# A change to a kernel

A Trainium2 kernel in raw Bass. Each change is traced through the code before it is run; then its result is given, and at the end why.

## The inputs

The reference program's inputs, by name, type and shape:

~~~text
L0_attn_a_x: float32 [8, 512, 1024]
L0_attn_a_wq_w: float32 [1024, 1024]
L0_attn_a_wq_b: float32 [1024]
L0_attn_a_wk_w: float32 [32, 1024]
L0_attn_a_wk_b: float32 [32]
L0_attn_a_wv_w: float32 [32, 1024]
L0_attn_a_wv_b: float32 [32]
L0_attn_a_wo_w: float32 [1024, 1024]
L0_attn_a_wo_b: float32 [1024]
L0_attn_b_w_down: float32 [128, 1024]
L0_attn_b_b_down: float32 [128]
L0_attn_b_w_up: float32 [1024, 128]
L0_attn_b_b_up: float32 [1024]
L0_attn_b_gate1: float32 []
L0_attn_b_hy_in_w: float32 [552, 128]
L0_attn_b_hy_conv_w: float32 [288, 1, 7]
L0_attn_b_hy_conv_b: float32 [288]
L0_attn_b_hy_dt_bias: float32 [4]
L0_attn_b_hy_A_log: float32 [4]
L0_attn_b_hy_D: float32 [4]
L0_attn_b_hy_fcD_w: float32 [4, 256]
L0_attn_b_hy_norm_w: float32 [256]
L0_attn_b_hy_out_w: float32 [128, 256]
L0_ffn_W_base: float32 [1024, 1024]
L0_ffn_b_base: float32 [1024]
L0_ffn_enc0: float32 [32, 1024]
L0_ffn_enc1: float32 [8, 1024]
L0_ffn_coefs0: float32 [3, 1024, 32]
L0_ffn_coefs1: float32 [3, 1024, 8]
L0_ffn_mask0: bool [3, 1024, 32]
L0_ffn_mask1: bool [3, 1024, 8]
~~~

## The kernel

This version passes the check below. Parts that the changes do not touch are left out, as marked.

~~~python
from contextlib import ExitStack
import concourse.bass as bass
from concourse import mybir
P = 128
EPS = 1e-5
ALU = mybir.AluOpType
ACT = mybir.ActivationFunctionType
AX = mybir.AxisListType
F32 = mybir.dt.float32
F32R = mybir.dt.float32r
BF16 = mybir.dt.bfloat16
U8 = mybir.dt.uint8
def attention_program(nc, x, wq_t, wkv_t, wo_t, bq, bkv, kv_scale, bo, ident, ident_b, causal_b, wq_split, x1):
    BATCH, T, D = x.shape
    HEAD = wkv_t.shape[1] // 4
    TILES, CH = T // P, D // P
    GROUPS, GH = D // P, P // HEAD
    HALF = 512
# ... lines 19 to 29 left out
    with ExitStack() as ctx:
        def sb(name, shape, dt=F32):
            return ctx.enter_context(nc.sbuf_tensor(name, shape, dt))
        def sem(name):
            return ctx.enter_context(nc.semaphore(name))
# ... lines 35 to 48 left out
        ones = sb("ones", [P, HEAD])
# ... lines 50 to 54 left out
        var_eps, inv_std, neg_half = sb("var_eps", [P, TILES]), sb("inv_std", [P, TILES]), sb("neg_half", [P, 1])
# ... lines 56 to 59 left out
        ps = ctx.enter_context(nc.psum_tensor("ps_attn", [P, 8, HALF], F32))
# ... lines 61 to 80 left out
        def moments(dve, b, t):
# ... lines 82 to 177 left out
        with nc.Block(no_gpsimd_drain=True) as block:
# ... lines 179 to 281 left out
            def _(pool):
# ... lines 283 to 292 left out
                def add_bias(b, n):
# ... lines 294 to 297 left out
                    rows = xr[:, n, :].rearrange("p (i m) -> p i m", i=2)
# ... lines 299 to 318 left out
            def _(act):
# ... lines 320 to 324 left out
                def copy_rows(G):
# ... lines 326 to 328 left out
                    nc.scalar.copy(top_rows[:, :], ps[0:GH * TILES, MISC, 0:P]).then_inc(top_rows_done, 1)
# ... lines 330 to 347 left out
                def finish_high(G):
# ... lines 349 to 351 left out
                    nc.scalar.copy(at_hi[:, G % GROUPS, :], att[:, G % 2, :]).then_inc(ohi_done, 1)
                def kv_out(b):
# ... lines 354 to 357 left out
                    nc.scalar.activation(kvf[:, :], ps[:, MISC, :], ACT.Identity, bias=bkv_scaled[:, :],
                                         scale=kvs_sb[:, :]).then_inc(kv_done, 1)
# ... lines 360 to 366 left out
                def wo_high(c):
# ... lines 368 to 370 left out
                    nc.scalar.copy(wo_part(wo_hi, c).rearrange("p a m -> p (a m)"), bo_rows[:, :]).then_inc(wohi_done, 1)
# ... lines 372 to 404 left out
            def _(dve):
                def x_low(b, t):
                    for h, bank in enumerate((PROJ, MISC)):
                        dve.wait_ge(xhi_done, 2 * (TILES * b + t) + h + 1)
                        cols = (slice(None), slice(4 * h, 4 * h + 4), slice(t * P, (t + 1) * P))
                        nc.vector.tensor_tensor(xn_lo[cols], ps[:, bank, :].rearrange("p (c t) -> p c t", t=P),
                                                xn_hi[cols].bitcast(F32), ALU.subtract).then_inc(xlo_done, 1)
# ... lines 412 to 422 left out
                def invert(G, part):
# ... lines 424 to 427 left out
                    cols = slice(part * P, (part + 1) * P)
                    nc.vector.reciprocal(att[:, G % 2, cols], ps[:, DEN, cols]).then_inc(inv_done, 1)
                def divide(G):
                    dve.wait_ge(inv_done, TILES * (G + 1))
                    nc.vector.tensor_tensor(att[:, G % 2, :], ps[:, AV, :], att[:, G % 2, :], ALU.mult).then_inc(att_done, 1)
# ... lines 433 to 448 left out
                def add_residual(b, run):
                    for t in range(TILES):
# ... lines 451 to 453 left out
                        half = xr[:, n, (t % 2) * HALF:(t % 2 + 1) * HALF]
                        nc.vector.tensor_tensor(half, ps[:, (PROJ, MISC)[t % 2], :], half, ALU.add).then_inc(y_added, 1)
# ... lines 456 to 505 left out
            def _(pe):
# ... lines 507 to 510 left out
                def q_part(G, chunks):
                    for c in chunks:
# ... lines 513 to 523 left out
                        mm = split_product(ps[:, PROJ, :], wq_hi[:, G % 2, c, :], wq_lo[:, G % 2, c, :], xn_hi[:, c, :], xn_lo[:, c, :],
                                           c == 0, c == CH - 1)
                        if c == CH - 1:
                            mm.then_inc(q_ready, 1)
                def transposes(b, t):
                    n = TILES * b + t
                    pe.wait_ge(xn_done, n + 1)
                    for h, bank in enumerate((PROJ, MISC)):
# ... lines 532 to 537 left out
                        for c in range(4):
                            mm = nc.tensor.transpose(ps[:, bank, c * P:(c + 1) * P],
                                                     xr[:, t, (4 * h + c) * P:(4 * h + c + 1) * P], ident_f)
                        mm.then_inc(xt_ready, 1)
                def kv_part(b, chunks):
                    for c in chunks:
                        if c == 0:
                            pe.wait_ge(xlo_done, 2 * TILES * (b + 1))
                        mm = split_product(ps[:, MISC, :], wkv_hi[:, c, :], wkv_lo[:, c, :], xn_hi[:, c, :], xn_lo[:, c, :],
                                           c == 0, c == CH - 1)
                        if c == CH - 1:
                            mm.then_inc(kv_ready, 1)
                def values(b):
                    pe.wait_ge(kv_done, b + 1)
                    for k in range(TILES):
                        mm = nc.tensor.transpose(ps[:, MISC, k * HEAD:(k + 1) * HEAD], kvf[3 * HEAD:4 * HEAD, k * P:(k + 1) * P],
                                                 ident_r[3 * HEAD:4 * HEAD, 3 * HEAD:4 * HEAD].bitcast(F32))
                    mm.then_inc(vt_ready, 1)
# ... lines 556 to 586 left out
                def turned_scores(G, u):
# ... lines 588 to 594 left out
                    for m, j in enumerate(heads):
                        mm = nc.tensor.matmul(ps[:, ST0 + n % 2, m * width:(m + 1) * width], k_stack[:, b % 2, k * P:(k + 1) * P],
                                              q_stack[:, G % 3, j, k * P:T], start=(m == 0), stop=(m == len(heads) - 1))
                    mm.then_inc(st_ready, 1)
                def weigh(G, blocks, last):
                    for k in blocks:
                        for bank, side in ((AV, v_sb[:, (G // GROUPS) % 2, k, :]), (DEN, ones[:, :])):
                            for j in range(GH):
                                mm = nc.tensor.matmul(ps[j * HEAD:(j + 1) * HEAD, bank, k * P:T], side, pt[k][:, j, :],
                                                      start=(k == 0), stop=(k == TILES - 1))
                    mm.then_inc(last, 1)
# ... lines 606 to 613 left out
                def output(b, run):
# ... lines 615 to 623 left out
                    for t in range(TILES):
# ... lines 625 to 630 left out
                        tok = slice(t * P, (t + 1) * P)
                        for c in range(CH):
                            mm = split_product(ps[:, (PROJ, MISC)[t % 2], :], at_hi[:, c, tok], at_lo[:, c, tok], w_hi[:, c, :],
                                               w_lo[:, c, :], c == 0, c == CH - 1)
                        mm.then_inc(y_ready, 1)
# ... lines 636 to 673 left out
def mixer_program(nc, x1, w, c, out):
    L, T, D = x1.shape
    PB = P // L
    TILES = 4
    STEPS = T // (PB * TILES)
    CH = D // P
    HALF = 512
    COLS = TILES * P
    DM = 128
    DIN, NH, DST, TAPS = 2 * DM, 4, 16, 7
    HD = DIN // NH
    C_ROW = 32
    RANK = w["enc"].shape[0]
    EXPERTS = w["coefs"].shape[2]
# ... lines 688 to 691 left out
    ORDER = [
        ("up", 0), ("add_up", 0), ("turn", (2, 3)), ("moments", (3, 0)), ("up", 1), ("add_up", 1), ("norm", (3, 0)), ("down", (2, 2)),
        ("up", 2), ("add_up", 2), ("turn", (3, 0)), ("up", 3), ("moments", (3, 1)), ("add_up", 3), ("norm", (3, 1)),
        ("gemm", (3, 0), 0), ("add", (3, 0), 0), ("turn", (3, 1)), ("h_in", 0), ("gemm", (3, 0), 1), ("h_conv", 0, 0),
        ("moments", (3, 2)), ("add", (3, 0), 1), ("norm", (3, 2)), ("gemm", (3, 1), 0), ("turn", (3, 2)), ("h_conv", 0, 1),
# ... lines 697 to 711 stand in the diff
        def sb(name, shape, dt=F32):
            return ctx.enter_context(nc.sbuf_tensor("m_" + name, shape, dt))
        def sem(name):
            return ctx.enter_context(nc.semaphore("m_" + name))
        w_hi, w_lo = sb("w_hi", [P, CH, D], F32R), sb("w_lo", [P, CH, D], F32R)
        wd_hi, wd_lo = sb("wd_hi", [P, CH, DM], F32R), sb("wd_lo", [P, CH, DM], F32R)
        xs = sb("xs", [P, 2, TILES, D])
        xn = sb("xn", [P, 2, D])
        xt_hi, xt_lo = sb("xt_hi", [P, CH, 3, P], F32R), sb("xt_lo", [P, CH, 3, P], F32R)
        stats, mean_var = sb("stats", [P, 2, 2, 6]), sb("mean_var", [P, 2, 2])
        var_eps, inv_std, neg_half = sb("var_eps", [P, 2]), sb("inv_std", [P, 2]), sb("neg_half", [P, TILES])
        h_mid, h_pair, feat = sb("h_mid", [P, 2, COLS]), sb("h_pair", [P, 2, COLS]), sb("feat", [P, 4, COLS])
# ... lines 724 to 730 stand in the diff
        dt_reach = sb("dt_reach", [P, TILES, 2 * NH, L])
        decay = sb("decay", [P, 2, TILES, NH, L])
        dt_mask = sb("dt_mask", [P, 2, TILES, NH, L])
# ... lines 734 to 746 stand in the diff
        def dft(n):
            return dft_pairs[n // 2][:, n % 2, :]
        def base(n):
            return base_pairs[n // 2][:, n % 2, :]
        mask, wsum = sb("mask", [P, CH, EXPERTS, RANK], U8), sb("wsum", [P, CH, RANK])
        names = ["up_t", "base_b", "up_b", "down_b", "gate", "wx_t", "wbc_t", "wz_t", "wdt_t", "conv_w", "conv_b", "dt_b",
                 "a_log", "d_row", "fcd_t", "norm_w", "wout_t"]
        par = {n: sb("p_" + n, list(w[n].shape)) for n in names}
        con = {n: sb("c_" + n, list(a.shape)) for n, a in c.items() if n != "dft_t"}
        a_row, wout, alpha, keep, skip = (sb("a_row", [P, 2 * NH]), sb("wout", [P, 2, DM]), sb("alpha", [P, 1]),
                                          sb("keep", [P, 1]), sb("skip", [P, 1]))
        ps = ctx.enter_context(nc.psum_tensor("ps_mixer", [P, 8, HALF], F32))
        late = ["base_b", "up_b", "up_t"]
        PARAMS, LATE = (len(names) - len(late) + len(con) + 1) * DMA, len(late) * DMA
# ... lines 761 to 765 left out
        setup, small, gate_exp, a_exp = sem("setup"), sem("small"), sem("gate_exp"), sem("a_exp")
# ... lines 767 to 776 left out
        dt_step, nabs_done, sp_exp, sp_inv, sp_step, sp_done, reach_done = (
            sem("dt_step"), sem("nabs_done"), sem("sp_exp"), sem("sp_inv"), sem("sp_step"), sem("sp_done"),
            sem("reach_done"))
        xf_done, bc_done, z_ready, z_done, xtok_ready, xtok_done = (sem("xf_done"), sem("bc_done"), sem("z_ready"),
                                                                    sem("z_done"), sem("xtok_ready"), sem("xtok_done"))
# ... lines 782 to 791 stand in the diff
            name, what = stage[0], stage[1]
            if isinstance(what, tuple):
                kind, t = what
                return turn - 1 if kind == 3 else turn if stage in (("turn", (2, 3)), ("down", (2, 2))) else turn + 1
            return turn - 1 if name in ("up", "add_up") else turn
        plan = [(stage[0], block_of(turn, stage), *stage[1:]) for turn in range(-1, STEPS + 1) for stage in ORDER
                if 0 <= block_of(turn, stage) < STEPS]
        head = [("moments", 0, (1, 0)), ("norm", 0, (1, 0)), ("moments", 0, (1, 1)), ("norm", 0, (1, 1)), ("basis", 0, None),
                ("turn", 0, (1, 0)), ("turn", 0, (1, 1)), ("weights", 0, None)]
        plan = head + [stage for stage in plan if stage not in head]
        events = [(i, *what) for name, i, what, *_ in plan if name == "turn"]
# ... lines 803 to 815 left out
        with nc.Block(no_gpsimd_drain=True) as block:
            @block.sync
            def _(sp):
# ... lines 819 to 825 left out
                def rows(matrix, k):
# ... lines 827 to 829 left out
                for k in range(CH // 2):
                    sp.dma_start(dft_pairs[k], rows(c["dft_t"], k)).then_inc(pair_in[k], DMA)
# ... lines 832 to 834 left out
                for k in range(CH // 2):
# ... lines 836 to 839 left out
                    sp.dma_start(base_pairs[k], rows(w["base_t"], k)).then_inc(pair_in[k], DMA)
                sp.dma_start(down_raw, w["down_t"]).then_inc(down_in, DMA)
                for n in late:
                    sp.dma_start(par[n][:], w[n]).then_inc(late_in, DMA)
# ... lines 844 to 855 left out
            def _(pool):
                def inv_sqrt(e):
                    pool.wait_ge(mv_done, e + 1)
                    s = slice(e % 2, e % 2 + 1)
                    nc.gpsimd.tensor_scalar(var_eps[:, s], mean_var[:, e % 2, 1:2], EPS, None, ALU.add).then_inc(eps_done, 1)
                    pool.wait_ge(eps_done, e + 1)
                    nc.gpsimd.tensor_tensor(inv_std[:, s], var_eps[:, s], neg_half[:, 0:1], ALU.pow).then_inc(std_done, 1)
                def post(e):
# ... lines 864 to 868 left out
                    if kind == 2:
                        for cols in pieces:
                            nc.gpsimd.tensor_tensor(stream[:, cols], stream[:, cols], xn[:, e % 2, cols], ALU.add).then_inc(up_bias, 1)
                        pool.wait_ge(up_bias, PIECES * (kind2.index(e) + 1))
                    b = par["up_b"] if kind == 2 else par["base_b"]
                    for cols in pieces:
                        nc.gpsimd.tensor_tensor(stream[:, cols], stream[:, cols], b[:, cols], ALU.add).then_inc(post_done, 1)
                def softplus(q):
# ... lines 877 to 883 left out
                    then(nc.gpsimd.tensor_tensor(s, y, t, ALU.mult))
                    then(nc.gpsimd.tensor_tensor(s2, s, s, ALU.mult))
                    then(nc.gpsimd.tensor_scalar(t, s2, 1.0 / 13, 1.0 / 11, ALU.mult, ALU.add))
                    for n in (9, 7, 5, 3, 1):
                        then(nc.gpsimd.tensor_tensor(t, t, s2, ALU.mult))
# ... lines 889 to 901 stand in the diff
                        pool.wait_ge(h_new, 2 * i)
# ... lines 903 to 909 stand in the diff
                        inv_sqrt(event(i, what))
                    elif name == "turn":
# ... lines 912 to 918 stand in the diff
            @block.scalar
            def _(act):
                def x_high(e):
                    for h in range(2):
                        act.wait_ge(xt_ready, 2 * e + h + 1)
                        nc.scalar.copy(xt_hi[:, 4 * h:4 * h + 4, e % 3, :],
                                       ps[:, XT0 + h, :].rearrange("p (c t) -> p c t", t=P)).then_inc(xhi_done, 1)
                def gelu(e):
# ... lines 927 to 930 left out
                    for n in range(2):
                        place = int((e + n) % 3 > (e + 1 - n) % 3)
                        nc.scalar.activation(h_mid[:, i % 2, (t + n) * P:(t + n + 1) * P], ps[:, DOWN, place * P:(place + 1) * P], ACT.Gelu,
                                             bias=par["down_b"][:, :]).then_inc(h_done, 1)
                def h_in(q):
                    for m in range(3):
                        rows = slice(0, P if m < 2 else C_ROW + DST)
                        act.wait_ge(xbc_ready, 3 * q + m + 1)
                        nc.scalar.activation(conv[rows, m, :], ps[rows, 4 + m, :], ACT.Identity, bias=par["conv_b"][rows, m:m + 1],
                                             scale=par["conv_w"][rows, m, TAPS - 1:TAPS]).then_inc(tap0_done, 1)
                    act.wait_ge(nabs_done, q + 1)
                    nc.scalar.activation(dt_tmp[:, :, :], dt_tmp[:, :, :], ACT.Exp).then_inc(sp_exp, 1)
                def h_gates(q):
                    for m in range(2):
                        act.wait_ge(taps_done, 3 * (TAPS - 1) * q + 3 * (TAPS - 2) + m + 1)
                        nc.scalar.activation(conv[:, m, :], conv[:, m, :], ACT.Silu).then_inc(xf_done, 1)
                    act.wait_ge(taps_done, 3 * (TAPS - 1) * (q + 1))
                    nc.scalar.activation(b_feat, b_feat, ACT.Silu).then_inc(bc_done, 1)
# ... lines 949 to 974 stand in the diff
                        nc.scalar.copy(h_next[:, :], ps[:, 6, :]).then_inc(h_new, 1)
                def weights():
                    for n in range(CH):
                        act.wait_ge(sum_done, n + 1)
                        nc.scalar.copy(w_hi[:, n, :], base(n)).then_inc(whi_done, 1)
                    act.wait_ge(down_in, DMA)
                    nc.scalar.copy(wd_hi[:, :, :], down_raw.rearrange("p (c m) -> p c m", c=CH)).then_inc(whi_done, 1)
                for n in con:
                    act.dma_start(con[n][:], c[n]).then_inc(params_in, DMA)
                act.dma_start(enc, w["enc"]).then_inc(params_in, DMA)
                for n in names:
                    if n not in late:
                        act.dma_start(par[n][:], w[n]).then_inc(params_in, DMA)
# ... lines 988 to 994 stand in the diff
                    elif name == "turn":
                        x_high(event(i, what))
                    elif name == "down":
                        gelu(event(i, what))
                    elif name in hydra:
                        hydra[name](2 * i + what)
            @block.vector
            def _(dve):
                def moments(e):
# ... lines 1004 to 1006 left out
                    elif kind == 2:
# ... lines 1008 to 1014 left out
                def norm(e):
# ... lines 1016 to 1022 left out
                    nc.vector.tensor_scalar(xn[:, e % 2, :], stream_of(e), mean_var[:, e % 2, 0:1], inv_std[:, e % 2:e % 2 + 1],
                                            ALU.subtract, ALU.mult).then_inc(xn_done, 1)
# ... lines 1025 to 1030 left out
                def add(e, h):
# ... lines 1032 to 1034 left out
                    half = stream_of(e)[:, h * HALF:(h + 1) * HALF]
                    nc.vector.tensor_tensor(half, ps[:, Y0 + h, :], half, ALU.add).then_inc(y_added, 1)
                def add_up(i, t):
                    if t == 0:
                        dve.wait_ge(post_done, PIECES * (event(i, (2, TILES - 1)) + 1))
                    for h in range(2):
                        dve.wait_ge(up_ready, 2 * (TILES * i + t) + h + 1)
                        half = xs[:, i % 2, t, h * HALF:(h + 1) * HALF]
                        nc.vector.tensor_tensor(half, ps[:, UP0 + h, :], half, ALU.add).then_inc(up_added, 1)
                def h_in(q):
                    dve.wait_ge(dt_ready, TILES * (q + 1))
                    nc.vector.tensor_tensor(dt_raw[:, :, :], ps[:, 7, 0:TILES * 2 * NH].rearrange("p (t n) -> p t n", t=TILES),
                                            par["dt_b"][:, None, :].to_broadcast([P, TILES, 2 * NH]), ALU.add).then_inc(dt_step, 1)
# ... lines 1048 to 1050 left out
                def h_conv(q, part):
                    taps = 3 * (TAPS - 1) * q
                    for j in range(1, 4) if part == 0 else range(4, TAPS):
                        for m in range(3):
# ... lines 1055 to 1058 left out
                            rows = slice(0, P if m < 2 else C_ROW + DST)
                            acc = conv[rows, m, :].rearrange("p (t n) -> p t n", t=TILES)[:, :, j * PB:P]
                            nc.vector.scalar_tensor_tensor(
                                acc, ps[rows, 4 + m, :].rearrange("p (t n) -> p t n", t=TILES)[:, :, 0:P - j * PB],
                                par["conv_w"][rows, m, TAPS - 1 - j:TAPS - j], acc, ALU.mult, ALU.add).then_inc(taps_done, 1)
# ... lines 1064 to 1069 left out
                def h_gates(q):
# ... lines 1071 to 1076 left out
                    nc.vector.tensor_tensor(dta[:, :, :], dt[:, :, :], a_row[:, None, :].to_broadcast([P, TILES, 2 * NH]),
                                            ALU.mult).then_inc(dt_step, 1)
                    dve.wait_ge(dt_step, 4 * q + 4)
                    nc.vector.tensor_tensor(dt_reach[:, :, :, :], dta[:, :, :, None].to_broadcast([P, TILES, 2 * NH, L]),
                                            con["reach"][:, None, :, :].to_broadcast([P, TILES, 2 * NH, L]),
                                            ALU.mult).then_inc(reach_done, 1)
                    for d in range(2):
                        nc.vector.tensor_tensor(dt_mask[:, d, :, :, :],
                                                dt[:, :, d * NH:(d + 1) * NH, None].to_broadcast([P, TILES, NH, L]),
                                                con["side"][:, d, None, None, :].to_broadcast([P, TILES, NH, L]),
                                                ALU.mult).then_inc(w_step, 1)
                def h_turn(q):
# ... lines 1089 to 1092 left out
                def h_weight(q):
# ... lines 1094 to 1096 left out
                    nc.vector.tensor_tensor(cb_fw[:, :, PB:P], cb_ps[:, :, 0:cut],
                                            con["before"][:, None, PB:P].to_broadcast([P, TILES, cut]), ALU.mult).then_inc(cb_step, 1)
                    nc.vector.tensor_tensor(cb[:, :, 0:cut], cb_ps[:, :, PB:P],
                                            con["after"][:, None, 0:cut].to_broadcast([P, TILES, cut]), ALU.mult).then_inc(cb_step, 1)
                    nc.vector.tensor_copy(cb[:, :, cut:P], con["ident"][:, None, cut:P].to_broadcast([P, TILES, PB])).then_inc(cb_step, 1)
# ... lines 1102 to 1104 left out
                    nc.vector.tensor_tensor(cb[:, :, 0:cut], cb[:, :, 0:cut],
                                            con["ident"][:, None, 0:cut].to_broadcast([P, TILES, cut]), ALU.add).then_inc(cb_done, 1)
                    dve.wait_ge(decay_ready, q + 1)
                    dve.wait_ge(decay_done, q + 1)
                    nc.vector.tensor_tensor(d_term[:, :, :], ps[:, 5, 256:256 + TILES * NH].rearrange("p (t h) -> p t h", t=TILES),
                                            par["d_row"][:, None, :].to_broadcast([P, TILES, NH]), ALU.add).then_inc(w_step, 1)
                    nc.vector.tensor_tensor(decay[:, :, :, :, :].rearrange("p d t h l -> p (d t h l)"),
                                            decay[:, :, :, :, :].rearrange("p d t h l -> p (d t h l)"),
                                            dt_mask[:, :, :, :, :].rearrange("p d t h l -> p (d t h l)"), ALU.mult).then_inc(w_step, 1)
                    dve.wait_ge(w_step, 6 * q + 4)
                    nc.vector.tensor_tensor(d_diag[:, :, :, :], d_term[:, :, :, None].to_broadcast([P, TILES, NH, L]),
                                            con["same"][:, None, None, :].to_broadcast([P, TILES, NH, L]), ALU.mult).then_inc(w_step, 1)
                    nc.vector.tensor_tensor(weight[:, :, :, :], decay[:, 0, :, :, :], decay[:, 1, :, :, :], ALU.add).then_inc(w_step, 1)
                    dve.wait_ge(w_step, 6 * q + 6)
                    nc.vector.tensor_tensor(weight[:, :, :, :], weight[:, :, :, :], d_diag[:, :, :, :], ALU.add).then_inc(w_done, 1)
# ... lines 1120 to 1142 stand in the diff
                        dve.wait_ge(skip_done, i + 1)
                        nc.vector.scalar_tensor_tensor(h_last[:, :], ps[:, 6, :], keep[:, :], h_skip[:, :], ALU.mult,
                                                       ALU.add).then_inc(h_new, 1)
                def mix_coefs():
                    dve.wait_ge(coefs_in, 2 * DMA)
                    nc.vector.tensor_tensor(coef[:, :, :, :], coef[:, :, :, :], mask[:, :, :, :], ALU.mult).then_inc(wsum_step, 1)
                    dve.wait_ge(wsum_step, 1)
                    nc.vector.tensor_tensor(wsum[:, :, :], coef[:, :, 0, :], coef[:, :, 1, :], ALU.add).then_inc(wsum_step, 1)
                    for n in range(2, EXPERTS):
                        dve.wait_ge(wsum_step, n)
                        nc.vector.tensor_tensor(wsum[:, :, :], wsum[:, :, :], coef[:, :, n, :], ALU.add).then_inc(
# ... lines 1154 to 1160 stand in the diff
                    nc.vector.reciprocal(alpha[:, :], keep[:, :]).then_inc(small, 1)
                    dve.wait_ge(small, 2)
                    nc.vector.tensor_scalar(keep[:, :], alpha[:, :], -1.0, 1.0, ALU.mult, ALU.add).then_inc(small, 1)
                    nc.vector.tensor_scalar(skip[:, :], alpha[:, :], 1.0, None, ALU.add).then_inc(small, 1)
                    dve.wait_ge(a_exp, 1)
                    nc.vector.tensor_scalar(a_row[:, :], a_row[:, :], -1.0, None, ALU.mult).then_inc(small, 1)
                    for k in range(2):
                        nc.vector.tensor_scalar(wout[:, k, :], par["wout_t"][:, k, :], par["norm_w"][:, k:k + 1], None,
                                                ALU.mult).then_inc(small, 1)
                def basis_out():
                    dve.wait_ge(basis_ready, 2)
                    nc.vector.tensor_copy(basis.rearrange("r (h n) -> r h n", h=2), ps[0:RANK, 0:2, :]).then_inc(basis_done, 1)
                def weight_low(n):
# ... lines 1174 to 1176 left out
                    else:
                        nc.vector.tensor_tensor(wd_lo[:, :, :], down_raw.rearrange("p (c m) -> p c m", c=CH),
                                                wd_hi[:, :, :].bitcast(F32), ALU.subtract).then_inc(wlo_done, 1)
                def weights():
                    for n in range(CH):
                        dve.wait_ge(pair_in[n // 2], 2 * DMA)
                        dve.wait_ge(delta_ready, 2 * (n + 1))
                        nc.vector.scalar_tensor_tensor(base(n).rearrange("p (h n) -> p h n", h=2),
                                                       ps[:, 4 + 2 * (n % 2):6 + 2 * (n % 2), :], SCALING,
                                                       base(n).rearrange("p (h n) -> p h n", h=2), ALU.mult, ALU.add
                                                       ).then_inc(sum_done, 1)
                        if n:
                            weight_low(n - 1)
# ... lines 1190 to 1196 stand in the diff
                        basis_out()
                    elif name == "weights":
                        weights()
                    elif name == "moments":
                        moments(event(i, what))
                    elif name == "norm":
                        norm(event(i, what))
                    elif name == "turn":
                        x_low(event(i, what))
                    elif name == "add":
                        add(event(i, what), *part)
                    elif name == "add_up":
                        add_up(i, what)
                    elif name == "h_conv":
                        h_conv(2 * i + what, *part)
# ... lines 1212 to 1216 left out
            def _(pe):
                def transposes(e):
                    pe.wait_ge(xn_done, e + 1)
                    for h in range(2):
                        if e:
                            pe.wait_ge(xlo_done, 2 * (e - 1) + h + 1)
                        for k in range(4):
                            mm = nc.tensor.transpose(ps[:, XT0 + h, k * P:(k + 1) * P],
                                                     xn[:, e % 2, (4 * h + k) * P:(4 * h + k + 1) * P], con["ident"][:, :])
                        mm.then_inc(xt_ready, 1)
# ... lines 1227 to 1230 left out
                def gemm(e, h):
# ... lines 1232 to 1238 left out
                    cols = slice(h * HALF, (h + 1) * HALF)
                    for k in range(CH):
                        if g == 0 and h == 0:
                            pe.wait_ge(wlo_done, k + 1)
                        mm = split_product(ps[:, Y0 + h, :], xt_hi[:, k, s, :], xt_lo[:, k, s, :], w_hi[:, k, cols],
                                           w_lo[:, k, cols], k == 0, k == CH - 1)
                    mm.then_inc(y_ready, 1)
                def down(e):
                    n, cols = kind2.index(e), turned_pair(e)
# ... lines 1248 to 1253 left out
                    for k in range(CH):
                        mm = split_product(ps[:, DOWN, 0:2 * P], wd_hi[:, k, :], wd_lo[:, k, :], xt_hi[:, k, cols, :],
                                           xt_lo[:, k, cols, :], k == 0, k == CH - 1)
                    mm.then_inc(down_ready, 1)
                def up(i, t):
                    if i == 0 and t == 0:
                        pe.wait_ge(late_in, LATE)
                    pe.wait_ge(h_new, 2 * (i + 1))
# ... lines 1262 to 1269 left out
                def h_in(q):
                    h = h_of(q)
                    if q:
                        pe.wait_ge(h_new, q)
# ... lines 1274 to 1277 left out
                    for t in range(TILES):
                        nc.tensor.matmul(ps[:, 7, t * 2 * NH:(t + 1) * 2 * NH], h[:, t * P:(t + 1) * P], par["wdt_t"][:, :],
                                         start=True, stop=True).then_inc(dt_ready, 1)
                    nc.tensor.matmul(ps[:, 4, :], par["wx_t"][:, 0:P], h, start=True, stop=True).then_inc(xbc_ready, 1)
                    nc.tensor.matmul(ps[:, 5, :], par["wx_t"][:, P:2 * P], h, start=True, stop=True).then_inc(xbc_ready, 1)
                    nc.tensor.matmul(ps[0:C_ROW + DST, 6, :], par["wbc_t"][:, :], h, start=True, stop=True).then_inc(xbc_ready, 1)
                def h_gates(q):
                    h = h_of(q)
# ... lines 1286 to 1295 stand in the diff
                    for k in range(2):
                        if k == 0:
                            pe.wait_ge(taps_done, taps + 3)
                        else:
                            pe.wait_ge(dt_step, 4 * q + 1)
                        for t in range(2 * k, 2 * k + 2):
                            for m in range(2):
                                mm = nc.tensor.transpose(ps[:, 6 + k, (t % 2) * DIN + m * P:(t % 2) * DIN + (m + 1) * P],
                                                         x_feat[:, m, t * P:(t + 1) * P], con["ident"][:, :])
                        mm.then_inc(xtok_ready, 1)
                def h_cb(q):
                    pe.wait_ge(bc_done, 2 * (q + 1))
                    pe.wait_ge(z_done, 2 * q + 1)
                    for t in range(TILES):
                        cols = slice(t * P, (t + 1) * P)
                        mm = nc.tensor.matmul(ps[:, 4, cols], b_feat[:, cols], c_feat[:, cols], start=True, stop=True)
                    mm.then_inc(cb_ready, 1)
                    pe.wait_ge(z_done, 2 * q + 2)
                    for t in range(TILES):
                        for m in range(2):
                            nc.tensor.matmul(ps[:, 5, 256 + t * NH:256 + (t + 1) * NH], x_feat[:, m, t * P:(t + 1) * P],
                                             par["fcd_t"][:, m, :], start=(m == 0), stop=(m == 1))
                    pe.wait_ge(reach_done, q + 1)
                    for d, between in ((0, "later"), (1, "earlier")):
                        n = TILES * NH * L
                        mm = nc.tensor.matmul(ps[:, 5, d * n:(d + 1) * n], con[between][:, :],
                                              dt_reach[:, :, d * NH:(d + 1) * NH, :].rearrange("p t h l -> p t (h l)"),
                                              start=True, stop=True)
                    mm.then_inc(decay_ready, 1)
                def h_mix(q):
# ... lines 1326 to 1350 stand in the diff
                def basis_product():
                    pe.wait_ge(wsum_done, 1)
                    for n in range(CH):
                        if n % 2 == 0:
                            pe.wait_ge(pair_in[n // 2], DMA)
                        for h in range(2):
                            mm = nc.tensor.matmul(ps[0:RANK, Y0 + h, :], wsum[:, n, :], dft(n)[:, h * HALF:(h + 1) * HALF],
                                                  start=(n == 0), stop=(n == CH - 1))
                            if n == CH - 1:
                                mm.then_inc(basis_ready, 1)
# ... lines 1361 to 1366 stand in the diff
                        if n >= 2:
                            pe.wait_ge(sum_done, n - 1)
                        for h in range(2):
                            nc.tensor.matmul(ps[:, 4 + 2 * (n % 2) + h, :], enc[:, n * P:(n + 1) * P],
                                             basis[:, h * HALF:(h + 1) * HALF], start=True, stop=True).then_inc(delta_ready, 1)
                for name, i, what, *part in plan:
                    if name == "basis":
                        basis_product()
                    elif name == "weights":
                        delta_product()
                    elif name == "turn":
                        transposes(event(i, what))
                    elif name == "gemm":
                        gemm(event(i, what), *part)
                    elif name == "down":
# ... lines 1382 to 1398 left out
def kernel(**inputs):
# ... lines 1400 to 1410 left out
    L, T, D = x.shape
    head = att["wk_w"].shape[0]
    PB = P // L
    NH, DIN = hyd["hy_fcD_w"].shape
    DM = hyd["w_down"].shape[0]
    DST = (hyd["hy_in_w"].shape[0] - 2 * DIN - 2 * NH) // 2
    TAPS = hyd["hy_conv_w"].shape[2]
    C_ROW = 32
    def rows(v, n=P):
# ... lines 1420 to 1450 left out
    mix = {
# ... lines 1452 to 1481 left out
~~~

## The check

Each version is built for the chip and then run in the instruction-level simulator with its race detector on. The run must end, and the outputs must be finite and agree with the reference within bounds. A version can fail by a data race, a semaphore race, a deadlock, NaN or inf, wrong values, a read of memory that it has not written, or a refusal by the build. The simulator fills memory that was never written with NaN and refuses most reads of bytes that still belong to an earlier tile.

## Change 1, to the kernel above

~~~diff
--- before.py
+++ after.py
@@ -697,15 +697,16 @@
         ("gemm", (3, 1), 1), ("add", (3, 1), 0), ("moments", (3, 3)), ("h_gates", 0), ("norm", (3, 3)), ("add", (3, 1), 1),
         ("gemm", (3, 2), 0), ("turn", (3, 3)), ("h_turn", 0), ("add", (3, 2), 0), ("moments", (1, 0)), ("gemm", (3, 2), 1),
         ("norm", (1, 0)), ("h_cb", 0), ("turn", (1, 0)), ("h_weight", 0), ("add", (3, 2), 1), ("gemm", (3, 3), 0), ("h_mix", 0), ("h_norm", 0),
-        ("moments", (1, 1)), ("add", (3, 3), 0), ("norm", (1, 1)), ("gemm", (3, 3), 1), ("h_back", 0), ("turn", (1, 1)),
-        ("add", (3, 3), 1), ("h_out", 0), ("gemm", (1, 0), 0), ("moments", (1, 2)), ("add", (1, 0), 0), ("norm", (1, 2)), ("h_in", 1),
-        ("gemm", (1, 0), 1), ("h_conv", 1, 0), ("add", (1, 0), 1), ("turn", (1, 2)), ("moments", (2, 0)), ("gemm", (1, 1), 0),
+        ("moments", (1, 1)), ("h_sum", 0), ("add", (3, 3), 0), ("norm", (1, 1)), ("gemm", (3, 3), 1), ("h_back", 0), ("turn", (1, 1)),
+        ("add", (3, 3), 1), ("h_scale", 0), ("gemm", (1, 0), 0), ("moments", (1, 2)), ("norm", (1, 2)), ("h_out", 0),
+        ("turn", (1, 2)), ("add", (1, 0), 0), ("h_in", 1),
+        ("gemm", (1, 0), 1), ("h_conv", 1, 0), ("add", (1, 0), 1), ("moments", (2, 0)), ("gemm", (1, 1), 0),
         ("add", (1, 1), 0), ("norm", (2, 0)), ("h_conv", 1, 1), ("gemm", (1, 1), 1), ("turn", (2, 0)), ("add", (1, 1), 1),
         ("moments", (2, 1)), ("h_gates", 1), ("norm", (2, 1)), ("gemm", (1, 2), 0), ("h_turn", 1), ("turn", (2, 1)),
         ("moments", (1, 3)), ("add", (1, 2), 0), ("norm", (1, 3)), ("gemm", (1, 2), 1), ("turn", (1, 3)), ("add", (1, 2), 1), ("h_cb", 1),
-        ("down", (2, 0)), ("h_weight", 1), ("gemm", (1, 3), 0), ("h_mix", 1), ("h_norm", 1), ("moments", (2, 2)),
-        ("add", (1, 3), 0), ("norm", (2, 2)), ("gemm", (1, 3), 1), ("h_back", 1), ("turn", (2, 2)), ("add", (1, 3), 1),
-        ("moments", (2, 3)), ("h_out", 1), ("norm", (2, 3)),
+        ("down", (2, 0)), ("h_weight", 1), ("h_mix", 1), ("h_norm", 1), ("moments", (2, 2)), ("h_sum", 1),
+        ("gemm", (1, 3), 0), ("norm", (2, 2)), ("h_back", 1), ("add", (1, 3), 0), ("h_scale", 1), ("gemm", (1, 3), 1),
+        ("h_out", 1), ("turn", (2, 2)), ("add", (1, 3), 1), ("moments", (2, 3)), ("norm", (2, 3)),
     ]
     Y0, XT0, DOWN, UP0 = 0, 2, 1, 5
     with ExitStack() as ctx:
@@ -724,7 +725,9 @@
         h_last, h_skip, conv, h_next = h_pair[:, 0], h_pair[:, 1], feat[:, 0:3], feat[:, 3]
         x_feat, b_feat, c_feat = conv[:, 0:2, :], conv[0:DST, 2, :], sb("c_feat", [DST, COLS])
         tok = sb("tok", [P, 3, TILES, DIN])
-        x_tok, z_gate, yz = tok[:, 0], tok[:, 1], tok[:, 2]
+        x_tok = tok[:, 0]
+        z_gate, yz = (tok[:, k].rearrange("p t n -> p (t n)").rearrange("p (k n) -> p k n", k=2) for k in (1, 2))
+        square, square_sum, o_tok = z_gate, z_gate[:, 0, :], tok[:, 2].rearrange("p t n -> p (t n)")[:, 0:COLS]
         dt_raw, dt_tmp, dt, dta = (sb("dt_raw", [P, TILES, 2 * NH]), sb("dt_tmp", [P, TILES, 2 * NH]),
                                    sb("dt", [P, TILES, 2 * NH]), sb("dta", [P, TILES, 2 * NH]))
         sp_s, sp_s2, sp_t, sp_log = (sb(n, [P, TILES, 2 * NH]) for n in ("sp_s", "sp_s2", "sp_t", "sp_log"))
@@ -734,13 +737,12 @@
         weight = sb("weight", [P, TILES, NH, L])
         d_term, d_diag = sb("d_term", [P, TILES, NH]), sb("d_diag", [P, TILES, NH, L])
         cb_fw, cb = sb("cb_fw", [P, TILES, P]), sb("cb", [P, TILES, P])
-        mixer = sb("mixer", [P, 2, NH, P])
-        square, sum_sq, y_std, y_inv = sb("square", [P, DIN]), sb("sum_sq", [P, TILES]), sb("y_std", [P, TILES]), sb("y_inv", [P, TILES])
-        yn_feat = sb("yn_feat", [P, 2, COLS])
+        mixer = sb("mixer", [P, TILES, NH, P])
+        y_std, y_inv, ones = sb("y_std", [P, TILES]), sb("y_inv", [P, TILES]), sb("ones", [P, 1])
         def flat(buffer):
             return buffer.rearrange("p a b c -> p (a b c)") if len(buffer.shape) == 4 else buffer.rearrange("p a b -> p (a b)")
-        coef = flat(mixer[:, :, :, :])[:, 0:CH * EXPERTS * RANK].rearrange("p (c e r) -> p c e r", c=CH, e=EXPERTS)
-        enc, basis, down_raw = flat(yn_feat[0:RANK, :, :]), flat(h_mid[0:RANK, :, :]), flat(h_pair[:, :, :])
+        coef = flat(mixer[:, 0:2, :, :])[:, 0:CH * EXPERTS * RANK].rearrange("p (c e r) -> p c e r", c=CH, e=EXPERTS)
+        enc, basis, down_raw = flat(mixer[0:RANK, 2:4, :, :]), flat(h_mid[0:RANK, :, :]), flat(h_pair[:, :, :])
         tok_pair = tok[:, 0:2].rearrange("p s t n -> p s (t n)")
         dft_pairs = [xn[:, :, :], feat[:, :, :].rearrange("p (s a) n -> p s (a n)", s=2), xs[:, 0, 2:4, :], tok_pair]
         base_pairs = [xs[:, 1, 0:2, :], xs[:, 1, 2:4, :], xs[:, 0, 2:4, :], tok_pair]
@@ -782,10 +784,9 @@
         cb_ready, cb_step, cb_done, decay_ready, decay_done, w_step, w_done = (
             sem("cb_ready"), sem("cb_step"), sem("cb_done"), sem("decay_ready"), sem("decay_done"),
             sem("w_step"), sem("w_done"))
-        mixer_done, ym_ready, yz_done, sq_done, ystd_done, yinv_done, yn_done = (
-            sem("mixer_done"), sem("ym_ready"), sem("yz_done"), sem("sq_done"), sem("ystd_done"),
-            sem("yinv_done"), sem("yn_done"))
-        yf_ready, yf_done, o_ready, h_new = sem("yf_ready"), sem("yf_done"), sem("o_ready"), sem("h_new")
+        mixer_done, ym_ready, yz_done, sq_done, sqsum_done, ystd_done, yinv_done = (
+            sem("mixer_done"), sem("ym_ready"), sem("yz_done"), sem("sq_done"), sem("sqsum_done"), sem("ystd_done"), sem("yinv_done"))
+        ss_ready, otok_done, o_ready, h_new = sem("ss_ready"), sem("otok_done"), sem("o_ready"), sem("h_new")
         x1_v = x1.rearrange("l (i t b) d -> i t l b d", t=TILES, b=PB)
         out_v = out.rearrange("l (i t b) d -> i t l b d", t=TILES, b=PB)
         def block_of(turn, stage):
@@ -889,13 +890,8 @@
                         then(nc.gpsimd.tensor_scalar(t, t, 1.0 / n, None, ALU.add))
                     nc.gpsimd.tensor_tensor(sp_log[:, :, :], t, s, ALU.mult).then_inc(sp_done, 1)
                 def hydra_inv_std(q):
-                    for t in range(TILES):
-                        n = TILES * q + t + 1
-                        pool.wait_ge(sq_done, n)
-                        nc.gpsimd.tensor_scalar(y_std[:, t:t + 1], sum_sq[:, t:t + 1], 1.0 / DIN, EPS, ALU.mult,
-                                                ALU.add).then_inc(ystd_done, 1)
-                        pool.wait_ge(ystd_done, n)
-                        nc.gpsimd.tensor_tensor(y_inv[:, t:t + 1], y_std[:, t:t + 1], neg_half[:, 0:1], ALU.pow).then_inc(yinv_done, 1)
+                    pool.wait_ge(ystd_done, q + 1)
+                    nc.gpsimd.tensor_tensor(y_inv[:, :], y_std[:, :], neg_half[:, :], ALU.pow).then_inc(yinv_done, 1)
                 def h_skipped(i):
                     pool.wait_ge(h_done, TILES * (i + 1))
                     if i:
@@ -903,7 +899,8 @@
                     nc.gpsimd.tensor_scalar(h_skip[:, :], h_mid[:, i % 2, :], skip[:, :], None, ALU.mult).then_inc(skip_done, 1)
                 nc.gpsimd.memset(neg_half[:, :], -0.5).then_inc(setup, 1)
                 nc.gpsimd.memset(cb_fw[:, :, :], 0.0).then_inc(setup, 1)
-                pool.wait_ge(setup, 2)
+                nc.gpsimd.memset(ones[:, :], 1.0).then_inc(setup, 1)
+                pool.wait_ge(setup, 3)
                 pool.wait_ge(params_in, PARAMS)
                 for name, i, what, *part in plan:
                     if name == "moments":
@@ -912,7 +909,7 @@
                         post(event(i, what))
                     elif name == "h_conv" and part == [1]:
                         softplus(2 * i + what)
-                    elif name == "h_norm":
+                    elif name == "h_back":
                         hydra_inv_std(2 * i + what)
                     elif name == "h_in" and what == 1:
                         h_skipped(i)
@@ -949,26 +946,16 @@
                     nc.scalar.activation(c_feat[:, :], conv[C_ROW:C_ROW + DST, 2, :], ACT.Silu).then_inc(bc_done, 1)
                     for k in range(2):
                         act.wait_ge(z_ready, 2 * q + k + 1)
-                        nc.scalar.activation(z_gate[:, 2 * k:2 * k + 2, :], ps[:, 4 + k, :].rearrange("p (t n) -> p t n", t=2),
-                                             ACT.Silu).then_inc(z_done, 1)
+                        nc.scalar.activation(z_gate[:, k, :], ps[:, 4 + k, :], ACT.Silu).then_inc(z_done, 1)
                 def h_cb(q):
                     act.wait_ge(decay_ready, q + 1)
                     nc.scalar.activation(decay[:, :, :, :, :].rearrange("p d t h l -> p (d t h l)"), ps[:, 5, 0:2 * TILES * NH * L],
                                          ACT.Exp).then_inc(decay_done, 1)
                 def h_norm(q):
-                    for t in range(TILES):
-                        act.wait_ge(yz_done, TILES * q + t + 1)
-                        if t or q:
-                            act.wait_ge(sq_done, TILES * q + t)
-                        nc.scalar.activation(square[:, :], yz[:, t, :], ACT.Square,
-                                             accum_out=sum_sq[:, t:t + 1]).then_inc(sq_done, 1)
-                    for t in range(TILES):
-                        act.wait_ge(yinv_done, TILES * q + t + 1)
-                        nc.scalar.activation(yz[:, t, :], yz[:, t, :], ACT.Identity, scale=y_inv[:, t:t + 1]).then_inc(yn_done, 1)
-                def h_back(q):
-                    for k in range(2):
-                        act.wait_ge(yf_ready, 2 * q + k + 1)
-                        nc.scalar.copy(yn_feat[:, k, :], ps[:, 4 + k, :]).then_inc(yf_done, 1)
+                    for half in range(2):
+                        cols = slice(half * 2 * P, (half + 1) * 2 * P)
+                        act.wait_ge(yz_done, 2 * q + half + 1)
+                        nc.scalar.activation(square[:, :, cols], yz[:, :, cols], ACT.Square).then_inc(sq_done, 1)
                 def h_out(q):
                     if q % 2 == 0:
                         act.wait_ge(o_ready, q + 1)
@@ -988,7 +975,7 @@
                 act.wait_ge(params_in, PARAMS)
                 nc.scalar.activation(alpha[:, :], par["gate"][:, :], ACT.Exp, scale=-1.0).then_inc(gate_exp, 1)
                 nc.scalar.activation(a_row[:, :], par["a_log"][:, :], ACT.Exp).then_inc(a_exp, 1)
-                hydra = {"h_in": h_in, "h_gates": h_gates, "h_cb": h_cb, "h_norm": h_norm, "h_back": h_back, "h_out": h_out}
+                hydra = {"h_in": h_in, "h_gates": h_gates, "h_cb": h_cb, "h_norm": h_norm, "h_out": h_out}
                 for name, i, what, *_ in plan:
                     if name == "weights":
                         weights()
@@ -1120,23 +1107,28 @@
                 def h_mix(q):
                     dve.wait_ge(w_done, q + 1)
                     dve.wait_ge(cb_done, q + 1)
-                    def mix(t):
-                        if t >= 2:
-                            dve.wait_ge(ym_ready, TILES * q + t - 1)
+                    for t in range(TILES):
+                        if q:
+                            dve.wait_ge(ym_ready, TILES * (q - 1) + t + 1)
                         nc.vector.tensor_tensor(
-                            mixer[:, t % 2, :, :].rearrange("p h (l b) -> p h l b", b=PB),
+                            mixer[:, t, :, :].rearrange("p h (l b) -> p h l b", b=PB),
                             cb[:, t, :].rearrange("p (l b) -> p l b", b=PB)[:, None, :, :].to_broadcast([P, NH, L, PB]),
                             weight[:, t, :, :, None].to_broadcast([P, NH, L, PB]), ALU.mult).then_inc(mixer_done, 1)
-                    def gate(t):
-                        dve.wait_ge(ym_ready, TILES * q + t + 1)
-                        if t == 0:
-                            dve.wait_ge(z_done, 2 * (q + 1))
-                        nc.vector.tensor_tensor(yz[:, t, :], ps[:, 6 + t % 2, 0:DIN], z_gate[:, t, :], ALU.mult).then_inc(yz_done, 1)
-                    mix(0)
-                    for t in range(TILES):
-                        if t + 1 < TILES:
-                            mix(t + 1)
-                        gate(t)
+                    dve.wait_ge(z_done, 2 * (q + 1))
+                    for half in range(2):
+                        cols = slice(half * 2 * P, (half + 1) * 2 * P)
+                        dve.wait_ge(ym_ready, TILES * q + 2 * (half + 1))
+                        nc.vector.tensor_tensor(yz[:, :, cols], ps[:, 6:8, cols], z_gate[:, :, cols], ALU.mult).then_inc(yz_done, 1)
+                def h_sum(q):
+                    dve.wait_ge(sq_done, 2 * (q + 1))
+                    nc.vector.tensor_tensor(square_sum, square[:, 0, :], square[:, 1, :], ALU.add).then_inc(sqsum_done, 1)
+                def h_back(q):
+                    dve.wait_ge(ss_ready, q + 1)
+                    nc.vector.tensor_scalar(y_std[:, :], ps[:, 5, 0:TILES], 1.0 / DIN, EPS, ALU.mult, ALU.add).then_inc(ystd_done, 1)
+                def h_scale(q):
+                    dve.wait_ge(yinv_done, q + 1)
+                    nc.vector.tensor_tensor(o_tok.rearrange("p (t m) -> p t m", t=TILES), ps[:, 4, :].rearrange("p (t m) -> p t m", t=TILES),
+                                            y_inv[:, :, None].to_broadcast([P, TILES, DM]), ALU.mult).then_inc(otok_done, 1)
                 def h_out(i, q):
                     if q == 1:
                         dve.wait_ge(o_ready, 2 * i + 2)
@@ -1154,7 +1146,7 @@
                             wsum_done if n == EXPERTS - 1 else wsum_step, 1)
                 def small_params():
                     dve.wait_ge(params_in, PARAMS)
-                    dve.wait_ge(setup, 2)
+                    dve.wait_ge(setup, 3)
                     dve.wait_ge(gate_exp, 1)
                     nc.vector.tensor_scalar(keep[:, :], alpha[:, :], 1.0, None, ALU.add).then_inc(small, 1)
                     dve.wait_ge(small, 1)
@@ -1190,7 +1182,8 @@
                     weight_low(CH - 1)
                     weight_low(CH)
                 mix_coefs()
-                hydra = {"h_in": h_in, "h_gates": h_gates, "h_turn": h_turn, "h_weight": h_weight, "h_mix": h_mix}
+                hydra = {"h_in": h_in, "h_gates": h_gates, "h_turn": h_turn, "h_weight": h_weight, "h_mix": h_mix,
+                         "h_sum": h_sum, "h_back": h_back, "h_scale": h_scale}
                 for name, i, what, *part in plan:
                     if name == "basis":
                         small_params()
@@ -1286,10 +1279,7 @@
                     taps = 3 * (TAPS - 1) * q + 3 * (TAPS - 2)
                     for k in range(2):
                         pe.wait_ge(taps_done, taps + k + 1)
-                        for t in range(2 * k, 2 * k + 2):
-                            mm = nc.tensor.matmul(ps[:, 4 + k, (t % 2) * DIN:(t % 2 + 1) * DIN], h[:, t * P:(t + 1) * P],
-                                                  par["wz_t"][:, :], start=True, stop=True)
-                        mm.then_inc(z_ready, 1)
+                        nc.tensor.matmul(ps[:, 4 + k, :], par["wz_t"][:, k * P:(k + 1) * P], h, start=True, stop=True).then_inc(z_ready, 1)
                 def h_turn(q):
                     taps = 3 * (TAPS - 1) * q + 3 * (TAPS - 2)
                     pe.wait_ge(xf_done, 2 * (q + 1))
@@ -1326,25 +1316,27 @@
                     pe.wait_ge(xtok_done, 2 * (q + 1))
                     for t in range(TILES):
                         pe.wait_ge(mixer_done, TILES * q + t + 1)
-                        if t >= 2:
-                            pe.wait_ge(yz_done, TILES * q + t - 1)
                         for n in range(NH):
-                            cols = slice(n * HD, (n + 1) * HD)
-                            mm = nc.tensor.matmul(ps[:, 6 + t % 2, cols], mixer[:, t % 2, n, :], x_tok[:, t, cols],
-                                                  start=True, stop=True)
+                            rows = slice(n % 2 * HD, (n % 2 + 1) * HD)
+                            mm = nc.tensor.matmul(ps[rows, 6 + n // 2, t * P:(t + 1) * P], x_tok[:, t, n * HD:(n + 1) * HD],
+                                                  mixer[:, t, n, :], start=True, stop=True)
                         mm.then_inc(ym_ready, 1)
                 def h_back(q):
                     pe.wait_ge(w_done, q + 1)
-                    pe.wait_ge(yn_done, TILES * (q + 1))
-                    for k in range(2):
-                        for t in range(TILES):
-                            mm = nc.tensor.transpose(ps[:, 4 + k, t * P:(t + 1) * P], yz[:, t, k * P:(k + 1) * P], con["ident"][:, :])
-                        mm.then_inc(yf_ready, 1)
+                    pe.wait_ge(yz_done, 2 * (q + 1))
+                    for t in range(TILES):
+                        cols = slice(t * P, (t + 1) * P)
+                        for k in range(2):
+                            nc.tensor.matmul(ps[:, 4, cols], yz[:, k, cols], wout[:, k, :], start=(k == 0), stop=(k == 1))
+                    pe.wait_ge(sqsum_done, q + 1)
+                    for t in range(TILES):
+                        mm = nc.tensor.matmul(ps[:, 5, t:t + 1], square_sum[:, t * P:(t + 1) * P], ones[:, :], start=True, stop=True)
+                    mm.then_inc(ss_ready, 1)
                 def h_out(q):
-                    pe.wait_ge(yz_done, TILES * (q + 1))
-                    for k in range(2):
-                        pe.wait_ge(yf_done, 2 * q + k + 1)
-                        mm = nc.tensor.matmul(ps[:, 6, :], wout[:, k, :], yn_feat[:, k, :], start=(k == 0), stop=(k == 1))
+                    pe.wait_ge(otok_done, q + 1)
+                    for t in range(TILES):
+                        cols = slice(t * P, (t + 1) * P)
+                        mm = nc.tensor.transpose(ps[:, 6, cols], o_tok[:, cols], con["ident"][:, :])
                     mm.then_inc(o_ready, 1)
                 hydra = {"h_in": h_in, "h_gates": h_gates, "h_turn": h_turn, "h_cb": h_cb, "h_mix": h_mix, "h_back": h_back,
                          "h_out": h_out}
@@ -1361,6 +1353,7 @@
                             elif n % 2 and h:
                                 mm.then_inc(basis_part, 1)
                     pe.wait_ge(params_in, PARAMS)
+                    pe.wait_ge(setup, 3)
                 def delta_product():
                     pe.wait_ge(basis_done, 1)
                     for n in range(CH):
~~~

### Trace

1. The diff, in order.
- ORDER gains `h_sum` and `h_scale`; `h_out` moves after norm (1,2), and turn (2,2) moves later.
- `z_gate` and `yz` become [P,2,512] views of `tok`; `square` and `square_sum` alias `z_gate`; `o_tok` aliases the first half of `yz`.
- `mixer` grows to four slots; `yn_feat`, `square` and `sum_sq` go; `ones` arrives; `coef` and `enc` now lie in `mixer`.
- Semaphores `sqsum_done`, `ss_ready`, `otok_done` are new; `yn_done`, `yf_ready`, `yf_done` go.
- Pool: one `pow`, and `setup` counts to 3.
- ScalarE: Silu per k, Square per half, `h_back` gone.
- VectorE: four mixes, two gates, `h_sum`, `h_back`, `h_scale`.
- TensorE: z in banks 4 and 5; mix output in 6 and 7, transposed; `h_back` in 4 and 5; `h_out` transposes into 6.

2. Space. `mixer` goes from 4096 to 8192 bytes per partition. `square` (1024), `yn_feat` (4096) and `sum_sq` (16) leave, and `ones` adds 4. The total shrinks.

3. Setup aliases. `coef` fits in `mixer[:, 0:2]`, 1024 elements, as before. `enc` takes `mixer[0:RANK, 2:4]`, 2*4*128 = 1024. Could the first mix overwrite `enc` while TensorE reads it? VectorE's `weights()` waits `delta_ready` 2*(n+1) for every n before any `h_mix`. Closed.

4. `ones`. Pool memsets it; `pool.wait_ge(setup, 3)` and `dve.wait_ge(setup, 3)` match three increments, and TensorE waits `setup` 3 in `basis_product`, long before `h_back`. `neg_half` is [P,4] and wholly set, so the [P,4] `pow` reads written bytes.

5. Algebra of the mix. `x_tok[:, t, n*64:(n+1)*64]` is stationary and `mixer[:, t, n, :]` moving, giving [64,128] at rows 0 or 64 of bank 6 + n//2. Head 3 lands in rows 64:128 of bank 7, which is feature 192 onward: chunk 1. z uses `wz_t[:, k*P:(k+1)*P]` with the moving `h` of 512 columns, one bank: the same feature layout. `h_back` contracts both chunks into [token, DM] with start at k=0; `square_sum` against `ones` gives [token,1]. The scale is per token and commutes with the product; `h_out` turns it back to [DM, token]. Values hold.

6. In-place aliases. Does Square overwrite `z_gate` too early? Half 0 writes columns 0:256 after `yz_done` 2q+1, so its gate has finished; half 1 uses other columns. `h_sum` waits `sq_done` 2(q+1). `o_tok` overwrites `yz[:, 0, :]` in `h_scale`, behind `yinv_done`, `ystd_done`, `ss_ready`; the last is on TensorE's final matmul of `h_back`, and matmuls complete in program order per the Trainium skill's TensorE page. Next trip: `yz` is rewritten after a later `ym_ready`, which follows `h_out`'s transposes on TensorE. `z_gate` is rewritten after `z_ready`, which follows `h_back`. Closed.

7. `y_std` and `y_inv` reuse. VectorE waits `yinv_done` q+1 in `h_scale` before the next `h_back`. Pool's next `pow` waits `ystd_done` q+2, reachable only through `ss_ready`, itself behind TensorE's wait on `otok_done` q+1. Closed.

8. Deadlock. For q=0: VectorE `h_sum` needs ScalarE's Square, which needs both gates, already issued. TensorE `h_back` follows gemm (3,3) half 1, fed by earlier adds. `h_scale` follows `h_back` on VectorE, and TensorE's `h_out` follows that. Turn (1,2) stands after `h_out` in all queues. For q=1, `h_back`, `h_scale`, gemm, `h_out`, turn (2,2) chain forward alike. Turn order is unchanged, so the slots e%3 and e%2 keep their owners; turn (2,2) reuses the slot of (2,0), consumed by the earlier `down`. No cycle in the printed lines.

9. Banks 4, 5 and 6 in the tail. `h_back` on TensorE waits `w_done`, after VectorE's reads of banks 4 and 5, and `yz_done` 2(q+1), after the gates' reads. VectorE reads bank 5 after `ss_ready`, bank 4 after `yinv_done`. TensorE's `h_in` of the next q follows `otok_done`. Closed.

10. Banks 6 and 7 in the mix. The old loop sent tile t to bank 6 + t%2, and TensorE held tile 2 with `pe.wait_ge(yz_done, TILES * q + t - 1)`, so gate and matmul sat in different banks. That wait is removed. Now every tile writes both banks, all 128 partitions, at columns t*128. The first gate waits only `ym_ready` 4q+2 and reads `ps[:, 6:8, cols]` with columns 0:256. What orders TensorE's tiles 2 and 3 after or before that read?

11. Run q=0. VectorE issues mixes 0 to 3, raising `mixer_done` to 4, then waits `z_done` 2 and `ym_ready` 2. TensorE at t=2 waits only `mixer_done` 3, at t=3 only 4. When `ym_ready` reaches 2, four matmuls of tile 2 and four of tile 3 may remain, and nothing makes them wait for `yz_done`. Nor does the gate wait for `ym_ready` 4. VectorE follows its last mix directly with the gate, just as `mixer_done` 4 releases TensorE's tile 3. The bytes differ (columns 0:256 against 256:512), so the values are undisturbed.

12. Do disjoint columns save it? The Trainium skill's PSUM page says a TensorE write and a VectorE read of one bank and quadrant at once collide, disjoint columns included, and that guarding goes by bank and quadrant. Tile 3's heads 0 and 1 cover all four quadrants of bank 6, heads 2 and 3 those of bank 7. The second gate waits `ym_ready` 4q+4 and is clean. The first is unordered in every trip.

13. Forecast. The aliases, counts and algebra close. The remaining fault is the first gate's read of banks 6 and 7 beside TensorE's writes of tiles 2 and 3, with no semaphore between them. Overlap is likely on the natural schedule, since tile 3 and the gate are released close together. Residual doubt: a detector that compares bytes only would see disjoint columns. A PSUM bank conflict is the expected first failure.

Verdict before the run: it fails with a data race (chance of passing: 35 in 100).

### Result

The version failed with a data race.

~~~text
PsumBankConflict: PSUM bank conflict (core 0): DVE READ(ps_mixer) and the earlier PE WRITE(ps_mixer) both use PSUM bank 6, partitions 0-31, and nothing orders them: the earlier instruction is PE instruction #8804 and engine DVE is only synchronized with PE instructions through #8799.
Prior Instruction I-24306 :  PE Matmult wait:S[m_mixer_done]>=4 out=[dt.float32@ps_mixer_set+3456:[[4096, 64], [1, 128]]] in=[dt.float32@m_mixer_set+1536:[[2048, 128], [1, 128]], dt.float32@m_tok_set+768:[[3072, 128], [1, 64]]] start_tensor_calc=True stop_tensor_calc=True tile_size=(128, 64) tile_position=(0, 0) 
Current Instruction I-20647 : DVE TensorTensor wait:S[m_ym_ready]>=2 out=[dt.float32@m_tok_set+2048:[[3072, 128], [512, 2], [1, 256]]] in=[dt.float32@ps_mixer_set+3072:[[4096, 128], [512, 2], [1, 256]], dt.float32@m_tok_set+1024:[[3072, 128], [512, 2], [1, 256]]] op=AluOpType.mult  update:S[m_yz_done]++1
~~~

## Trying a fix

Steps 10 to 12 found it. PE #8804, waiting `m_mixer_done` >= 4, is tile 3's head 0 in bank 6; the gate's `m_ym_ready` >= 2 covers only #8799, the end of tile 1. Both gates must follow all four tiles, since every tile writes both banks.

~~~diff
--- before.py
+++ after.py
@@ -1118,5 +1118,5 @@
                     for half in range(2):
                         cols = slice(half * 2 * P, (half + 1) * 2 * P)
-                        dve.wait_ge(ym_ready, TILES * q + 2 * (half + 1))
+                        dve.wait_ge(ym_ready, TILES * (q + 1))
                         nc.vector.tensor_tensor(yz[:, :, cols], ps[:, 6:8, cols], z_gate[:, :, cols], ALU.mult).then_inc(yz_done, 1)
                 def h_sum(q):
~~~

At 4 * (q + 1) both gates follow tile 3's last matmul, so no write of banks 6 and 7 in `h_mix` remains beside the reads. All four mixes precede the gates on VectorE, and TensorE's tiles wait for no gate, so no cycle arises. Counts and space stay. The next writes of these banks follow `yz_done` in `h_back`. The main risk is a second fault, in the reordered stages whose waits are partly left out. Chance of passing: 85 in 100.

The patched version passed the check.

The pass confirms the bank conflict as the fault and shows no second one in the simulator; the patched version was not run on a chip. The patch cures it: the first gate's read can no longer overlap the writes of tiles 2 and 3. "Both gates must follow all four tiles" is too strong: a TensorE wait for `yz_done` 2q+1 before tile 2 would also order them, and the second gate already waited for 4q+4.

## Why change 1 failed

The deciding rule is the Trainium skill's PSUM page: a TensorE write and a VectorE read of one bank and quadrant at once collide, disjoint columns included. Before the change, alternate tiles used alternate banks, and TensorE's wait for `yz_done` kept tiles 2 and 3 from their banks until the gates of tiles 0 and 1 were done. A chip would be harmed whenever the two overlap: an error, and colliding reads mostly return wrong data.

The trace in hindsight. The forecast before the run was right, and by the true cause: steps 10 to 12 decided it.

Step 10 is false in "waits only `ym_ready` 4q+2": the gate also stands behind `dve.wait_ge(z_done, 2 * (q + 1))`. That does not alter the finding, since `z_done` orders no tile 2 or 3 matmul of `h_mix`. Step 11 is false in "so the values are undisturbed": that follows for a comparison of bytes, but by the PSUM rule a colliding read mostly returns wrong data on a chip.

The first result settles step 13's doubt: disjoint columns do not satisfy this detector. The patched version's pass agrees with step 13 that the remaining fault lay in the first gate. Step 8 leans partly on left-out `gemm` and `down` lines; the pass showed no deadlock there.

To carry over. When a change spreads each tile's matmul output across PSUM banks or drops a wait of the writer, check every VectorE or ScalarE access of those banks by bank and quadrant, not by columns: each matmul into the same bank and quadrant must be ordered before it or after it.
